# A change to a kernel

A Trainium2 kernel in Tile for eight cores. Each change is traced through the code before it is run; then its result is given, and at the end why.

## The inputs

From the reference program:

~~~python
kernel_name = 'mk_cond_resid_d4_seqx_r4_5e9815'
~~~

The reference program's inputs, by name, type and shape, before any split over the cores:

~~~text
x: bfloat16 [64, 64, 256]
cond_1024: bfloat16 [64, 256]
L0_cond_Wx: bfloat16 [256, 256]
L0_cond_Wh: bfloat16 [256, 256]
L0_cond_b: bfloat16 [256]
L1_cond_WQ_w: bfloat16 [256, 1024]
L1_cond_WQ_b: bfloat16 [1024]
L1_cond_WK_w: bfloat16 [256, 1024]
L1_cond_WK_b: bfloat16 [1024]
L1_cond_WV_w: bfloat16 [256, 1024]
L1_cond_WV_b: bfloat16 [1024]
L1_cond_WO_w: bfloat16 [1024, 256]
L1_cond_WO_b: bfloat16 [256]
L2_cond_Wx: bfloat16 [256, 1024]
L2_cond_Wh: bfloat16 [256, 1024]
L2_cond_b: bfloat16 [1024]
L3_cond_Wx: bfloat16 [256, 256]
L3_cond_Wh: bfloat16 [256, 256]
L3_cond_b: bfloat16 [256]
~~~

## The kernel

This version passes the check below. Lines that stand in the diff are not repeated here, as marked.

~~~python
from concourse import mybir
from concourse.masks import make_identity
F = mybir.dt.float32
B = mybir.dt.bfloat16
AF = mybir.ActivationFunctionType
OP = mybir.AluOpType
AX = mybir.AxisListType
T = 64
# ... lines 9 to 18 stand in the diff
def kernel(tc, ins, outs):
    nc = tc.nc
    pe, act, dve, pool, sp = nc.tensor, nc.scalar, nc.vector, nc.gpsimd, nc.sync
# ... lines 22 to 185 stand in the diff
                                mm(ps[:, cc_, 0:wd], w[:, k, c * 128:(c + 1) * 128], X1[:, k, ta:tb, :])
                        yield
                        for cc_ in range(2):
                            c = c2 * 2 + cc_
# ... lines 190 to 340 stand in the diff
                R = slice(0, nt * NB)
                X4 = wk.tile([128, 2, TB, NB], B, name="X4")[:, :, 0:nt, :]
                dve.tensor_tensor(X4, X3[:, :, t0:t1, :], H3[:, :, t0:t1, :], OP.add)
                px = pa.tile([128, 2, 128], B, name="pxo", tag="at")
                for c in range(2):
                    pe.transpose(px[R, c, :], X4[:, c, :, :].rearrange("p t n -> p (t n)"), I[:])
# ... lines 347 to 387 stand in the diff
                    s3i += 1
                nstep = 1 if t < 48 else 2
                if t == T - 1:
                    nstep = len(l3q)
                for _ in range(nstep):
                    if l3q:
                        l3_step(l3q.pop(0))
                        l3done += 1
# ... lines 396 to 409 stand in the diff
~~~

## The check

Each version is built for the chip and then run in the instruction-level simulator with its race detector on. The run must end, and the outputs must be finite and agree with the reference within bounds. A version can fail by a data race, a semaphore race, a deadlock, NaN or inf, wrong values, a read of memory that it has not written, or a refusal by the build. The simulator fills memory that was never written with NaN and refuses most reads of bytes that still belong to an earlier tile. Tile gives a tile its slot at its first write; tiles of one tag take their slots in the order in which the code first writes them, while other ready work may be reordered; a deadlock over slots is found when the kernel is built.

## Change 1, to the kernel above

~~~diff
--- before.py
+++ after.py
@@ -9,10 +9,10 @@
 NB = 8
 TB = 16
 NBLK = T // TB
-CB = TB * NB
 ABLK = [(0, 8), (8, 16), (16, 32), (32, 48), (48, 64)]
-OBLK = [(0, 16), (16, 32), (32, 48), (48, 56), (56, 60), (60, 64)]
+OBLK = [(0, 16), (16, 32), (32, 48), (48, 56), (56, 60), (60, 62), (62, 63), (63, 64)]
 S3 = [0, 8, 16, 24, 32, 40, 48, 52, 56, 58, 60, 61, 62, 63, 64]
+LEAD = 33
 def input_shard_spec():
     s = ("core_a", "core_b", "hbm")
     return {"x": (s, None, None), "cond_1024": (s, None)}
@@ -22,164 +22,186 @@
     out = outs[0]
     def mm(o, l, r, start=False):
         return pe.matmul(o, l, r, start=start, stop=True, skip_group_check=True)
+    def tn(ap):
+        return ap.rearrange("p c (t n) -> p c t n", n=NB)
     with (
         tc.tile_pool(name="cst", bufs=1) as cst,
         tc.tile_pool(name="wk", bufs=2) as wk,
         tc.psum_pool(name="pp", bufs=1) as pp,
-        tc.psum_pool(name="pa", bufs=2) as pa,
+        tc.psum_pool(name="pa", bufs=3) as pa,
     ):
         every = [cst.tile([128, 8, 256], B, name=f"every{b}") for b in range(len(OBLK))]
-        with tc.collective(replica_groups=[list(range(8))], shared_outs=[e[0:(b - a) * NB] for e, (a, b) in zip(every, OBLK)], sems=len(OBLK)) as cc:
+        with tc.collective(replica_groups=[list(range(8))], shared_outs=[e[0:(b - a) * NB] for e, (a, b) in zip(every, OBLK)],
+                           sems=len(OBLK)) as cc:
+            brow = cst.tile([128, 128], B, name="brow")
+            crow = cst.tile([128, 256], B, name="crow")
+            dve.memset(brow[:], 0.0)
+            dve.memset(crow[:], 0.0)
+            warm = cst.tile([128, 1], F, name="warm")
+            dve.memset(warm[:], 0.0)
             xr = cst.tile([128, NBLK, 256], B, name="xr")
             xv = ins["x"].rearrange("n (b t) d -> b t n d", b=NBLK)
-            for b in range(NBLK):
-                for tt in range(TB):
-                    pass
-            for b in range(NBLK):
+            def xload(b):
                 sp.dma_start(out=xr[:, b, :], in_=xv[b])
             def wload(eng, name, k, m):
                 w = cst.tile([128, k, m], B, name="w_" + name)
                 eng.dma_start(out=w[:], in_=ins[name].rearrange("(k p) m -> p k m", p=128))
                 return w
-            brow = cst.tile([128, 128], B, name="brow")
-            crow = cst.tile([128, 256], B, name="crow")
-            pool.memset(brow[:], 0.0)
-            pool.memset(crow[:], 0.0)
             boff = {}
             o = 0
-            W0x = wload(act, "L0_cond_Wx", 2, 256)
-            W0h = wload(act, "L0_cond_Wh", 2, 256)
             for nm, n in [("L0_cond_b", 2), ("L1_cond_WQ_b", 8), ("L1_cond_WK_b", 8), ("L1_cond_WV_b", 8),
                           ("L1_cond_WO_b", 2), ("L2_cond_b", 8), ("L3_cond_b", 2)]:
                 boff[nm] = o
-                sp.dma_start(out=brow[o:o + n, :], in_=ins[nm].rearrange("(c p) -> c p", p=128))
+                pool.dma_start(out=brow[o:o + n, :], in_=ins[nm].rearrange("(c p) -> c p", p=128))
                 o += n
-            sp.dma_start(out=crow[0:8, :], in_=ins["cond_1024"][:, :])
-            WK = wload(act, "L1_cond_WK_w", 2, 1024)
-            WQ = wload(sp, "L1_cond_WQ_w", 2, 1024)
-            WV = wload(act, "L1_cond_WV_w", 2, 1024)
+            xload(0)
+            W0x = wload(act, "L0_cond_Wx", 2, 256)
+            act.dma_start(out=crow[0:8, :], in_=ins["cond_1024"][:, :])
+            W0h = wload(sp, "L0_cond_Wh", 2, 256)
+            act.activation(warm[:], warm[:], AF.Sigmoid)
+            WK = wload(sp, "L1_cond_WK_w", 2, 1024)
+            WQ = wload(act, "L1_cond_WQ_w", 2, 1024)
+            xload(1)
+            WV = wload(sp, "L1_cond_WV_w", 2, 1024)
             WO = wload(sp, "L1_cond_WO_w", 8, 256)
             W2x = wload(sp, "L2_cond_Wx", 2, 1024)
-            W2h = wload(act, "L2_cond_Wh", 2, 1024)
+            W2h = wload(sp, "L2_cond_Wh", 2, 1024)
+            xload(2)
+            xload(3)
             W3x = wload(sp, "L3_cond_Wx", 2, 256)
-            W3h = wload(act, "L3_cond_Wh", 2, 256)
+            W3h = wload(sp, "L3_cond_Wh", 2, 256)
             I = cst.tile([128, 128], B, name="I")
             make_identity(nc, I[:])
             E2 = cst.tile([128, 2], B, name="E2")
             pool.memset(E2[:], 0.0)
             pool.memset(E2[0:64, 0:1], 0.125)
             pool.memset(E2[64:128, 1:2], 0.125)
-            maskf = cst.tile([128, 8], F, name="maskf")
             mt = cst.tile([128, TB, 8], F, name="mt")
             pool.memset(mt[:], 0.0)
             pool.affine_select(out=mt[:], in_=mt[:], compare_op=OP.not_equal, fill=1.0, base=0,
                                pattern=[[-8, TB], [-1, 8]], channel_multiplier=1)
-            dve.tensor_reduce(maskf[:], mt[:].rearrange("p t n -> p n t"), AX.X, OP.max)
+            maskf = cst.tile([128, 8], F, name="maskf")
+            Kb = cst.tile([128, 8, T + 2, NB], B, name="Kb")
+            pool.memset(Kb[:, :, 0, :], 0.0)
+            pool.memset(Kb[:, :, T + 1, :], 0.0)
+            avx = cst.tile([128, 8 * 130], B, name="avx")
+            pool.memset(avx[:], 0.0)
+            pbuf = [cst.tile([128, 128], B, name=f"pbuf{i}") for i in range(2)]
+            for q in pbuf:
+                pool.memset(q[:], 0.0)
+            D0 = [cst.tile([128, 16, 2], F, name=f"D0{i}") for i in range(2)]
+            for d in D0:
+                pool.memset(d[:], 0.0)
             Sel = cst.tile([128, 24, 2, 64], B, name="Sel")
             pool.memset(Sel[:], 0.0)
             pool.affine_select(out=Sel[:], in_=Sel[:], compare_op=OP.not_equal, fill=1.0, base=0,
                                pattern=[[-2, 24], [-1, 2], [0, 64]], channel_multiplier=1)
-            pbuf = [cst.tile([128, 128], B, name=f"pbuf{i}") for i in range(2)]
-            for q in pbuf:
-                pool.memset(q[:], 0.0)
             xT = cst.tile([128, 2, T, NB], B, name="xT")
             bc = cst.tile([128, 40], F, name="bc")
             bcb = cst.tile([128, 40], B, name="bcb")
             cT = cst.tile([128, 2, NB], B, name="cT")
-            for b in range(NBLK):
-                px = pa.tile([128, 2, CB], B, name="px", tag="at")
+            def xtrans(b):
+                px = pa.tile([128, 2, 128], B, name="px", tag="at")
                 for c in range(2):
                     pe.transpose(px[:, c, :], xr[:, b, c * 128:(c + 1) * 128], I[:])
-                dve.tensor_copy(xT[:, :, b * TB:(b + 1) * TB, :], px[:].rearrange("p c (t n) -> p c t n", n=NB))
-                if b == 0:
-                    pb = pa.tile([128, 128], B, name="pb", tag="at")
-                    pe.transpose(pb[:], brow[:], I[:])
-                    dve.tensor_copy(bcb[:], pb[:, 0:40])
-                    dve.tensor_copy(bc[:], pb[:, 0:40])
-                    pc = pa.tile([128, 2, 128], B, name="pc", tag="at")
-                    for c in range(2):
-                        pe.transpose(pc[:, c, :], crow[:, c * 128:(c + 1) * 128], I[:])
-                    dve.tensor_copy(cT[:], pc[:, :, 0:NB])
+                dve.tensor_copy(xT[:, :, b * TB:(b + 1) * TB, :], tn(px[:]))
+            xtrans(0)
+            pc = pa.tile([128, 2, 128], B, name="pc", tag="at")
+            for c in range(2):
+                pe.transpose(pc[:, c, :], crow[:, c * 128:(c + 1) * 128], I[:])
+            dve.tensor_copy(cT[:], pc[:, :, 0:NB])
+            pb = pa.tile([128, 128], B, name="pb", tag="at")
+            pe.transpose(pb[:], brow[:], I[:])
+            dve.tensor_copy(bcb[:], pb[:, 0:40])
+            dve.tensor_copy(bc[:], pb[:, 0:40])
+            dve.tensor_reduce(maskf[:], mt[:].rearrange("p t n -> p n t"), AX.X, OP.max)
             H0 = cst.tile([128, 2, T, NB], B, name="H0")
             X1 = cst.tile([128, 2, T, NB], B, name="X1")
-            Kb = cst.tile([128, 8, T + 2, NB], B, name="Kb")
             X2 = cst.tile([128, 2, T, NB], B, name="X2")
             H2 = cst.tile([128, 2, T, NB], B, name="H2")
             X3 = cst.tile([128, 2, T, NB], B, name="X3")
             H3 = cst.tile([128, 2, T, NB], B, name="H3")
-            pool.memset(Kb[:, :, 0, :], 0.0)
-            pool.memset(Kb[:, :, T + 1, :], 0.0)
-            D0 = [cst.tile([128, 16, 2], F, name=f"D0{i}") for i in range(2)]
-            for d in D0:
-                pool.memset(d[:], 0.0)
-            HALF = 32
-            P0 = None
-            def bias_bank(P, off):
-                mm(P[:].rearrange("p c t n -> p c (t n)"), I[:],
-                   bcb[:, off:off + 2].unsqueeze(2).broadcast_to([128, 2, HALF * NB]), start=True)
-            def l0_proj(P, h, t0, t1):
+            def bcast(off, n, w):
+                return bcb[:, off:off + n].unsqueeze(2).broadcast_to([128, n, w])
+            P03 = pp.tile([128, 4, 16 * NB], F, name="P03")
+            GFO = pp.tile([128, 4, 16 * NB], F, name="GFO")
+            GI = pp.tile([128, 2, 32 * NB], F, name="GI")
+            GG = pp.tile([128, 2, 32 * NB], F, name="GG")
+            CT = pp.tile([128, 2, 64], F, name="CT")
+            mm(P03[:, 0:2, :], I[:], bcast(boff["L0_cond_b"], 2, 128), start=True)
+            mm(P03[:, 2:4, :], I[:], bcast(boff["L3_cond_b"], 2, 128))
+            def ring(P, c0, nch, size, t0, t1):
+                s = (t0 % size) * NB
+                return P[:, c0:c0 + nch, s:s + (t1 - t0) * NB]
+            def reseed(P, c0, nch, size, t0, t1, off):
+                dve.tensor_copy(ring(P, c0, nch, size, t0, t1), bcast(off, nch, (t1 - t0) * NB))
+            def proj(P, c0, size, W, col, X, t0, t1):
                 for m in range(2):
                     for k in range(2):
-                        mm(P[:, m, t0 - h * HALF:t1 - h * HALF, :], W0x[:, k, m * 128:(m + 1) * 128], xT[:, k, t0:t1, :])
-            def l0_step(P, h, t):
+                        mm(ring(P, c0 + m, 1, size, t0, t1), W[:, k, col + m * 128:col + (m + 1) * 128], X[:, k, t0:t1, :])
+            def rec(P, c0, size, W, col, Hs, t):
                 for m in range(2):
                     for k in range(2):
-                        rhs = cT[:, k, :] if t == 0 else H0[:, k, t - 1, :]
-                        mm(P[:, m, t - h * HALF, :], W0h[:, k, m * 128:(m + 1) * 128], rhs)
-                act.activation(H0[:, :, t, :], P[:, :, t - h * HALF, :], AF.Tanh)
+                        mm(ring(P, c0 + m, 1, size, t, t + 1), W[:, k, col + m * 128:col + (m + 1) * 128],
+                           cT[:, k, :] if t == 0 else Hs[:, k, t - 1, :])
             def l0_gen():
-                for h in range(2):
-                    P0 = pp.tile([128, 2, HALF, NB], F, name="P0")
-                    bias_bank(P0, boff["L0_cond_b"])
-                    for t0 in range(h * HALF, (h + 1) * HALF, TB):
-                        l0_proj(P0, h, t0, t0 + TB)
-                        for t in range(t0, t0 + TB):
-                            l0_step(P0, h, t)
-                            yield t
+                for t in range(T):
+                    if t % 8 == 0:
+                        if t >= 16:
+                            reseed(P03, 0, 2, 16, t, t + 8, boff["L0_cond_b"])
+                        proj(P03, 0, 16, W0x, 0, xT, t, t + 8)
+                    rec(P03, 0, 16, W0h, 0, H0, t)
+                    act.activation(H0[:, :, t, :], ring(P03, 0, 2, 16, t, t + 1), AF.Tanh)
+                    yield t
             l0 = l0_gen()
             l0_done = [-1]
             def l0_until(t):
                 while l0_done[0] < min(t, T - 1):
                     l0_done[0] = next(l0)
             akx = cst.tile([128, 8, NB, 2], B, name="akx")
-            avx = cst.tile([128, 8, NB, 16], B, name="avx")
             Y = cst.tile([128, 256], B, name="Y")
-            pool.memset(akx[:], 0.0)
-            pool.memset(avx[:], 0.0)
-            for (w, bo, kind) in [(WK, boff["L1_cond_WK_b"], 0), (WV, boff["L1_cond_WV_b"], 1)]:
+            def a_setup_k():
                 pk = pa.tile([128, 8, NB], F, name="pk", tag="at")
+                mm(pk[:], I[:], bcast(boff["L1_cond_WK_b"], 8, NB), start=True)
                 for c in range(8):
                     for k in range(2):
-                        mm(pk[:, c, :], w[:, k, c * 128:(c + 1) * 128], cT[:, k, :], start=(k == 0))
+                        mm(pk[:, c, :], WK[:, k, c * 128:(c + 1) * 128], cT[:, k, :])
+                dve.tensor_tensor(akx[:].rearrange("p c n g -> p (c n) g"),
+                                  pk[:].rearrange("p c n -> p (c n)").unsqueeze(2).broadcast_to([128, 64, 2]),
+                                  E2[:].unsqueeze(1).broadcast_to([128, 64, 2]), OP.mult)
+            def a_setup_v():
+                pk = pa.tile([128, 8, NB], F, name="pk", tag="at")
+                mm(pk[:], I[:], bcast(boff["L1_cond_WV_b"], 8, NB), start=True)
                 for c in range(8):
-                    for g in range(2):
-                        sl = slice(g * 64, (g + 1) * 64)
-                        if kind == 0:
-                            dst = akx[sl, c, :, g]
-                        else:
-                            dst = avx[sl, c, :, 2 * c + g]
-                        dve.tensor_scalar(dst, pk[sl, c, :], bc[sl, bo + c:bo + c + 1], 0.125 if kind == 0 else 1.0, OP.add, OP.mult)
-            py = pa.tile([128, 256], F, name="py", tag="at")
-            for c in range(8):
-                mm(py[:], avx[:, c, :, :], WO[:, c, :], start=(c == 0))
-            dve.tensor_copy(Y[:], py[:])
+                    for k in range(2):
+                        mm(pk[:, c, :], WV[:, k, c * 128:(c + 1) * 128], cT[:, k, :])
+                for g in range(2):
+                    q = slice(g * 64, (g + 1) * 64)
+                    dst = avx[q, :].rearrange("p (c x) -> p c x", x=130)[:, :, 0:128].rearrange("p c (n h) -> p c n h", h=16)[:, :, :, g]
+                    dve.tensor_copy(dst, pk[q])
+                py = pa.tile([128, 256], F, name="py", tag="at")
+                for c in range(8):
+                    mm(py[:], avx[:, c * 128:(c + 1) * 128], WO[:, c, :], start=(c == 0))
+                dve.tensor_copy(Y[:], py[:])
             def attn_block(b):
                 t0, t1 = ABLK[b]
                 nt = t1 - t0
                 CB = nt * NB
+                R = slice(0, CB)
                 k0 = 0 if b == 0 else t0 + 1
                 k1 = min(t1 + 1, T)
-                dve.tensor_tensor(X1[:, :, k0:k1, :], xT[:, :, k0:k1, :], H0[:, :, k0:k1, :], OP.add)
-                yield
-                Qt = wk.tile([128, 8, TB * NB], B, name="Q")
-                Q = Qt[:, :, 0:CB]
                 kw = (k1 - k0) * NB
                 hv = pool if b >= 2 else dve
+                l0_until(k1 - 1)
+                dve.tensor_tensor(X1[:, :, k0:k1, :], xT[:, :, k0:k1, :], H0[:, :, k0:k1, :], OP.add)
+                yield
+                Q = wk.tile([128, 8, TB * NB], B, name="Q")[:, :, R]
+                prod = wk.tile([128, 3, 8, TB * NB], B, name="prod")[:, :, :, R]
                 for c2 in range(4):
+                    s2 = slice(2 * c2, 2 * c2 + 2)
                     for nm, w, bo, ta, tb, wd in [("psk", WK, "L1_cond_WK_b", k0, k1, kw), ("psq", WQ, "L1_cond_WQ_b", t0, t1, CB)]:
                         ps = pa.tile([128, 2, 256], F, name=nm, tag="at")
-                        o = boff[bo] + 2 * c2
-                        mm(ps[:, :, 0:wd], I[:], bcb[:, o:o + 2].unsqueeze(2).broadcast_to([128, 2, wd]), start=True)
+                        mm(ps[:, :, 0:wd], I[:], bcast(boff[bo] + 2 * c2, 2, wd), start=True)
                         for cc_ in range(2):
                             c = c2 * 2 + cc_
                             for k in range(2):
@@ -190,151 +212,139 @@
                             dst = Kb[:, c, k0 + 1:k1 + 1, :] if nm == "psk" else Q[:, c, :].rearrange("p (t n) -> p t n", n=NB)
                             act.activation(dst, ps[:, cc_, 0:wd].rearrange("p (t n) -> p t n", n=NB), AF.Copy)
                         yield
-                prod = wk.tile([128, 3, 8, TB * NB], B, name="prod")[:, :, :, 0:CB]
+                    for j in range(3):
+                        hv.tensor_tensor(tn(prod[:, j, s2, :]), tn(Q[:, s2, :]), Kb[:, s2, t0 + j:t1 + j, :], OP.mult)
+                    yield
+                if b == 0:
+                    a_setup_k()
                 S = pa.tile([128, 512], F, name="S", tag="at")
-                R = slice(0, CB)
                 Sj = S[R, 0:48].rearrange("p (j h) -> p j h", j=3)
                 Sa = S[R, 64:192].rearrange("p (n h) -> p n h", n=NB)
                 first = True
-                for c2 in range(4):
+                for c in range(8):
+                    mm(Sa[:, :, 2 * c:2 * c + 2], Q[:, c, :], akx[:, c, :, :], start=first)
+                    first = False
                     for j in range(3):
-                        hv.tensor_tensor(prod[:, j, 2 * c2:2 * c2 + 2, :].rearrange("p c (t n) -> p c t n", n=NB),
-                                         Q[:, 2 * c2:2 * c2 + 2, :].rearrange("p c (t n) -> p c t n", n=NB),
-                                         Kb[:, 2 * c2:2 * c2 + 2, t0 + j:t1 + j, :], OP.mult)
+                        mm(Sj[:, j, 2 * c:2 * c + 2], prod[:, j, c, :], E2[:])
+                    if c % 2:
                         yield
-                    for cc_ in range(2):
-                        c = 2 * c2 + cc_
-                        mm(Sa[:, :, 2 * c:2 * c + 2], Q[:, c, :], akx[:, c, :, :], start=first)
-                        first = False
-                        for j in range(3):
-                            mm(Sj[:, j, 2 * c:2 * c + 2], prod[:, j, c, :], E2[:])
-                    yield
                 SS = wk.tile([128, 4, 16], F, name="SS")[R]
                 sm = wk.tile([128, NB, 16], F, name="sm")[R]
                 mk = maskf[R].unsqueeze(2).broadcast_to([CB, NB, 16])
+                dve.tensor_tensor(sm, Sa, mk, OP.mult)
                 dve.tensor_copy(SS[:, 0:3, :], Sj)
-                dve.tensor_tensor(sm[:], Sa, mk, OP.mult)
-                yield
-                dve.tensor_reduce(SS[:, 3, :], sm[:].rearrange("p n h -> p h n"), AX.X, OP.add)
+                yield
+                dve.tensor_reduce(SS[:, 3, :], sm.rearrange("p n h -> p h n"), AX.X, OP.add)
                 mx = wk.tile([128, 16], F, name="mx")[R]
-                dve.tensor_reduce(mx[:], SS[:].rearrange("p j h -> p h j"), AX.X, OP.max)
+                dve.tensor_reduce(mx, SS.rearrange("p j h -> p h j"), AX.X, OP.max)
                 yield
                 sd = wk.tile([128, 4, 16], F, name="sd")[R]
-                dve.tensor_tensor(sd[:], SS[:], mx[:].unsqueeze(1).broadcast_to([CB, 4, 16]), OP.subtract)
+                dve.tensor_tensor(sd, SS, mx.unsqueeze(1).broadcast_to([CB, 4, 16]), OP.subtract)
                 e1 = wk.tile([128, 4, 16], F, name="e1")[R]
                 e2 = wk.tile([128, 4, 16], F, name="e2")[R]
-                act.activation(e1[:], sd[:], AF.Sigmoid)
-                act.activation(e2[:], sd[:], AF.Sigmoid, scale=-1.0)
-                yield
-                dve.reciprocal(e2[:], e2[:])
-                dve.tensor_tensor(e1[:], e1[:], e2[:], OP.mult)
+                act.activation(e2, sd, AF.Sigmoid, scale=-1.0)
+                act.activation(e1, sd, AF.Sigmoid)
+                yield
+                dve.reciprocal(e2, e2)
+                dve.tensor_tensor(e1, e1, e2, OP.mult)
                 yield
                 su = wk.tile([128, 16], F, name="su")[R]
-                dve.tensor_reduce(su[:], e1[:].rearrange("p j h -> p h j"), AX.X, OP.add)
-                dve.reciprocal(su[:], su[:])
+                dve.tensor_reduce(su, e1.rearrange("p j h -> p h j"), AX.X, OP.add)
+                dve.reciprocal(su, su)
                 p = pbuf[b % 2]
-                dve.tensor_tensor(p[R, 0:64].rearrange("p (j h) -> p j h", j=4), e1[:], su[:].unsqueeze(1).broadcast_to([CB, 4, 16]), OP.mult)
-                yield
-                pax = wk.tile([128, NB, 16], B, name="pax")[R]
-                dve.tensor_tensor(pax[:], p[R, 48:64].unsqueeze(1).broadcast_to([CB, NB, 16]), mk, OP.mult)
+                dve.tensor_tensor(p[R, 0:64].rearrange("p (j h) -> p j h", j=4), e1, su.unsqueeze(1).broadcast_to([CB, 4, 16]), OP.mult)
+                yield
                 ppt = pa.tile([128, 128], B, name="ppt", tag="at")
                 pe.transpose(ppt[:, R], p[R, :], I[R, R])
                 pT = wk.tile([128, 128], B, name="pT")
                 dve.tensor_copy(pT[:, R], ppt[:, R])
-                yield
-                ppa = pa.tile([128, 128], B, name="ppa", tag="at")
-                pe.transpose(ppa[:, R], pax[:].rearrange("p n h -> p (n h)"), I[R, R])
-                PA = wk.tile([128, 128], B, name="PA")
-                dve.tensor_copy(PA[:, R], ppa[:, R])
-                yield
-                V = wk.tile([128, 3, 8, TB * NB], B, name="V")[:, :, :, 0:CB]
-                att = wk.tile([128, 8, TB * NB], B, name="att")[:, :, 0:CB]
+                pax = wk.tile([128, NB, 16], B, name="pax")[R]
+                hv.tensor_tensor(pax, p[R, 48:64].unsqueeze(1).broadcast_to([CB, NB, 16]), mk, OP.mult)
+                yield
+                V = wk.tile([128, 3, 8, TB * NB], B, name="V")[:, :, :, R]
+                att = wk.tile([128, 8, TB * NB], B, name="att")[:, :, R]
                 for c2 in range(4):
                     s2 = slice(2 * c2, 2 * c2 + 2)
                     for j in range(3):
                         pv = pa.tile([128, 2, 128], F, name="pv", tag="at")
                         for cc_ in range(2):
                             c = 2 * c2 + cc_
-                            mm(pv[:, cc_, 0:CB], Sel[:, j * 8 + c, :, :].rearrange("p g d -> p (g d)"), pT[:, R], start=(cc_ == 0))
-                        dve.tensor_tensor(V[:, j, s2, :].rearrange("p c (t n) -> p c t n", n=NB),
-                                          pv[:, :, 0:CB].rearrange("p c (t n) -> p c t n", n=NB),
-                                          Kb[:, s2, t0 + j:t1 + j, :], OP.mult)
+                            mm(pv[:, cc_, R], Sel[:, j * 8 + c, :, :].rearrange("p g d -> p (g d)"), pT[:, R], start=(cc_ == 0))
+                        dve.tensor_tensor(tn(V[:, j, s2, :]), tn(pv[:, :, R]), Kb[:, s2, t0 + j:t1 + j, :], OP.mult)
                         if j == 1:
                             hv.tensor_tensor(att[:, s2, :], V[:, 0, s2, :], V[:, 1, s2, :], OP.add)
                         if j == 2:
                             hv.tensor_tensor(att[:, s2, :], att[:, s2, :], V[:, 2, s2, :], OP.add)
                         yield
+                if b == 0:
+                    a_setup_v()
+                ppa = pa.tile([128, 128], B, name="ppa", tag="at")
+                pe.transpose(ppa[:, R], pax.rearrange("p n h -> p (n h)"), I[R, R])
+                PA = wk.tile([128, 128], B, name="PA")
+                dve.tensor_copy(PA[:, R], ppa[:, R])
+                yield
                 po = pa.tile([128, 2, 128], F, name="po", tag="at")
+                mm(po[:, :, R], I[:], bcast(boff["L1_cond_WO_b"], 2, CB), start=True)
                 for m in range(2):
-                    mm(po[:, m, R], Y[:, m * 128:(m + 1) * 128], PA[:, R], start=(m == 0))
+                    mm(po[:, m, R], Y[:, m * 128:(m + 1) * 128], PA[:, R])
                 for c in range(8):
                     for m in range(2):
                         mm(po[:, m, R], WO[:, c, m * 128:(m + 1) * 128], att[:, c, :])
                     if c % 2 == 1:
                         yield
-                for m in range(2):
-                    ob = boff["L1_cond_WO_b"] + m
-                    dve.scalar_tensor_tensor(X2[:, m, t0:t1, :], po[:, m, R].rearrange("p (t n) -> p t n", n=NB), bc[:, ob:ob + 1],
-                                             X1[:, m, t0:t1, :], OP.add, OP.add)
-                yield
-            G = {}
+                dve.tensor_tensor(X2[:, :, t0:t1, :], tn(po[:, :, R]), X1[:, :, t0:t1, :], OP.add)
+                yield
+            BL2 = boff["L2_cond_b"]
             state = {}
-            def l2_proj(b):
-                t0, t1 = ABLK[b]
-                h = t0 // HALF
-                for gi, g in [(1, "f"), (0, "i"), (3, "g"), (2, "o")]:
-                    if t0 % HALF == 0:
-                        G[g] = pp.tile([128, 2, HALF, NB], F, name="G" + g)
-                        bias_bank(G[g], boff["L2_cond_b"] + 2 * gi)
-                    for m in range(2):
-                        for k in range(2):
-                            col = gi * 256 + m * 128
-                            mm(G[g][:, m, t0 - h * HALF:t1 - h * HALF, :], W2x[:, k, col:col + 128], X2[:, k, t0:t1, :])
+            def l2_unit(u):
+                t0, t1 = 8 * u, 8 * u + 8
+                if u == 0:
+                    mm(GFO[:], I[:], bcast(BL2 + 2, 4, 128), start=True)
+                    mm(GI[:], I[:], bcast(BL2 + 0, 2, 256), start=True)
+                    mm(GG[:], I[:], bcast(BL2 + 6, 2, 256), start=True)
+                if u >= 2:
+                    reseed(GFO, 0, 4, 16, t0, t1, BL2 + 2)
+                if u >= 4:
+                    reseed(GI, 0, 2, 32, t0, t1, BL2 + 0)
+                    reseed(GG, 0, 2, 32, t0, t1, BL2 + 6)
+                yield
+                for P, c0, size, gi in [(GFO, 0, 16, 1), (GI, 0, 32, 0), (GG, 0, 32, 3), (GFO, 2, 16, 2)]:
+                    proj(P, c0, size, W2x, gi * 256, X2, t0, t1)
                     yield
+            def un(ap):
+                return ap.rearrange("p (c n) -> p c n", c=2)
             def l2_step(t):
-                tl = t % HALF
-                gs = {}
                 D = D0[t % 2]
                 D1 = wk.tile([128, 16, 2], F, name="D1")
                 gf = wk.tile([128, 2, 8], F, name="gf")
                 go = wk.tile([128, 2, 8], F, name="go")
-                dst = {"f": (gf[:], AF.Sigmoid), "i": (D[:, :, 1].rearrange("p (c n) -> p c n", c=2), AF.Sigmoid),
-                       "g": (D1[:, :, 0].rearrange("p (c n) -> p c n", c=2), AF.Tanh), "o": (go[:], AF.Sigmoid)}
-                for gi, g in [(1, "f"), (0, "i"), (3, "g"), (2, "o")]:
-                    for m in range(2):
-                        for k in range(2):
-                            col = gi * 256 + m * 128
-                            rhs = cT[:, k, :] if t == 0 else H2[:, k, t - 1, :]
-                            mm(G[g][:, m, tl, :], W2h[:, k, col:col + 128], rhs)
-                    d, fn = dst[g]
-                    act.activation(d, G[g][:, :, tl, :], fn)
-                    if g == "f":
-                        if t == 0:
-                            dve.memset(D1[:, :, 1], 0.0)
-                        else:
-                            dve.tensor_tensor(D1[:, :, 1], gf[:].rearrange("p c n -> p (c n)"), state["c"][:, :, 1], OP.mult)
-                c = wk.tile([128, 16, 2], F, name="c")
-                dve.tensor_tensor_scan(c[:].rearrange("p u s -> p (u s)"), D[:].rearrange("p u s -> p (u s)"),
+                c_new = CT[:, t % 2, 0:32].rearrange("p (u s) -> p u s", s=2)
+                c_old = CT[:, (t + 1) % 2, 0:32].rearrange("p (u s) -> p u s", s=2)
+                tcn = CT[:, t % 2, 32:48]
+                rec(GFO, 0, 16, W2h, 256, H2, t)
+                act.activation(gf[:], ring(GFO, 0, 2, 16, t, t + 1), AF.Sigmoid)
+                if t == 0:
+                    dve.memset(D1[:, :, 1], 0.0)
+                else:
+                    dve.tensor_tensor(D1[:, :, 1], gf[:].rearrange("p c n -> p (c n)"), c_old[:, :, 1], OP.mult)
+                rec(GI, 0, 32, W2h, 0, H2, t)
+                act.activation(un(D[:, :, 1]), ring(GI, 0, 2, 32, t, t + 1), AF.Sigmoid)
+                rec(GG, 0, 32, W2h, 768, H2, t)
+                act.activation(un(D1[:, :, 0]), ring(GG, 0, 2, 32, t, t + 1), AF.Tanh)
+                rec(GFO, 2, 16, W2h, 512, H2, t)
+                act.activation(go[:], ring(GFO, 2, 2, 16, t, t + 1), AF.Sigmoid)
+                dve.tensor_tensor_scan(CT[:, t % 2, 0:32], D[:].rearrange("p u s -> p (u s)"),
                                        D1[:].rearrange("p u s -> p (u s)"), 0.0, OP.mult, OP.add)
-                state["c"] = c
-                tcn = wk.tile([128, 2, 8], F, name="tcn")
-                act.activation(tcn[:], c[:, :, 1].rearrange("p (c n) -> p c n", c=2), AF.Tanh)
-                dve.tensor_tensor(H2[:, :, t, :], go[:], tcn[:], OP.mult)
+                act.activation(tcn, c_new[:, :, 1], AF.Tanh)
+                dve.tensor_tensor(H2[:, :, t, :], go[:], un(tcn), OP.mult)
             def l3_proj(t0, t1):
-                if t0 % HALF == 0:
-                    G["3"] = pp.tile([128, 2, HALF, NB], F, name="P3")
-                    bias_bank(G["3"], boff["L3_cond_b"])
-                h = t0 // HALF
                 dve.tensor_tensor(X3[:, :, t0:t1, :], X2[:, :, t0:t1, :], H2[:, :, t0:t1, :], OP.add)
-                for m in range(2):
-                    for k in range(2):
-                        mm(G["3"][:, m, t0 - h * HALF:t1 - h * HALF, :], W3x[:, k, m * 128:(m + 1) * 128], X3[:, k, t0:t1, :])
+                if t0 >= 16:
+                    reseed(P03, 2, 2, 16, t0, t1, boff["L3_cond_b"])
+                proj(P03, 2, 16, W3x, 0, X3, t0, t1)
             def l3_step(t):
-                for m in range(2):
-                    for k in range(2):
-                        rhs = cT[:, k, :] if t == 0 else H3[:, k, t - 1, :]
-                        mm(G["3"][:, m, t % HALF, :], W3h[:, k, m * 128:(m + 1) * 128], rhs)
-                act.activation(H3[:, :, t, :], G["3"][:, :, t % HALF, :], AF.Tanh)
+                rec(P03, 2, 16, W3h, 0, H3, t)
+                act.activation(H3[:, :, t, :], ring(P03, 2, 2, 16, t, t + 1), AF.Tanh)
             def out_block(b):
                 t0, t1 = OBLK[b]
                 nt = t1 - t0
@@ -347,41 +357,50 @@
                 xo = wk.tile([128, 256], B, name="xo")
                 dve.tensor_copy(xo[R], px[R].rearrange("p c f -> p (c f)"))
                 cc.remote_dma_broadcast_einops(every[b][R], xo[R], remote_sem=cc.sems[b], repeat="R p f -> S p R f")
+            step = [-1]
             def attn_all(b):
                 yield from attn_block(b)
-                while ABLK[b][0] == HALF and step[0] < HALF:
-                    yield
-                yield from l2_proj(b)
-            step = [0]
+                for u in range(ABLK[b][0] // 8, ABLK[b][1] // 8):
+                    while step[0] < 8 * u - 8:
+                        yield "wait"
+                    yield from l2_unit(u)
             def drain(g):
                 for _ in g:
                     pass
             l0_until(ABLK[0][1])
             drain(attn_all(0))
+            xtrans(1)
             l0_until(ABLK[1][1])
+            xtrans(2)
+            xtrans(3)
             def bg_gen():
                 for b in range(1, len(ABLK)):
-                    for v in attn_all(b):
+                    for v in attn_block(b):
                         yield b
                     yield b
-            NP = 62
+            units = list(range(ABLK[0][1] // 8, T // 8))
             bg = bg_gen()
             cur = [1]
             def pull(n):
                 for _ in range(n):
                     cur[0] = next(bg, len(ABLK))
-            done_b = 0
+            def traced(t):
+                b = next(i for i, (a, e) in enumerate(ABLK) if a <= t < e)
+                return cur[0] > b
             s3i = 0
             l3q = []
             l3done = 0
             for t in range(T):
                 step[0] = t
-                for b, (a, e) in enumerate(ABLK):
-                    if t == a and b > 0:
-                        while cur[0] <= b and cur[0] < len(ABLK):
-                            pull(1)
+                if t % 8 == 0 and t > 0:
+                    while not traced(t):
+                        pull(1)
+                if units and 8 * units[0] == t:
+                    drain(l2_unit(units.pop(0)))
                 with tc.high_priority():
                     l2_step(t)
+                while units and traced(8 * units[0]) and 8 * units[0] - 9 <= t:
+                    drain(l2_unit(units.pop(0)))
                 if t + 1 == S3[s3i + 1]:
                     l3_proj(S3[s3i], S3[s3i + 1])
                     l3q += list(range(S3[s3i], S3[s3i + 1]))
@@ -396,14 +415,16 @@
                         for b, (a, e) in enumerate(OBLK):
                             if l3done == e:
                                 out_block(b)
-                l0_until(33 + t)
-                if t < 8:
-                    pull(8)
-                else:
-                    pull(4)
+                l0_until(LEAD + t)
+                pull(8 if t < 8 else 4)
+            ov = out.rearrange("(r n) t d -> r t n d", n=NB)
+            ot = out.rearrange("(r n) t d -> t n r d", n=NB)
             for b, (a, e) in enumerate(OBLK):
                 R = slice(0, (e - a) * NB)
                 cc.wait_inc(cc.sems[b], 16, acquire=[every[b][R]])
-                ov = out.rearrange("(r n) t d -> r t n d", n=NB)
-                for r in range(8):
-                    sp.dma_start(out=ov[r, a:e], in_=every[b][R, r, :])
+                if e - a < 8:
+                    for t in range(a, e):
+                        sp.dma_start(out=ot[t], in_=every[b][(t - a) * NB:(t - a + 1) * NB, :, :])
+                else:
+                    for r in range(8):
+                        sp.dma_start(out=ov[r, a:e], in_=every[b][R, r, :])
~~~

### Trace

1. The hunks, in order.
   - Constants: global `CB` goes, `OBLK` has 8 blocks (last ones 2, 1, 1 steps), `LEAD = 33`.
   - Pools: `pa` takes 3 buffers. `every` tiles and `sems` become 8.
   - Setup: DMA queues and memsets move; `xload`, `xtrans`, `warm` are new; `avx` is flat, 1040 wide.
   - PSUM: `P03`, `GFO`, `GI`, `GG`, `CT` replace the six half-sequence banks; `ring`, `reseed`, `proj`, `rec` index them.
   - Attention: `prod` moves into the projection loop; `a_setup_k/v` run inside block 0; the WO bias goes into `po`.
   - LSTM: state `c` and `tcn` move to PSUM `CT`. Loop: units of 8 steps. Tail: per-step output DMAs.

2. Space. `P03` and `GFO` are 4*128*4 = 2048 bytes, `GI` and `GG` 2*256*4 = 2048, `CT` 512 padded to one bank: 5 banks. `pa` has one tag "at", largest tile 2048 bytes, 3 slots: 8 banks, exactly what PSUM has. SBUF grows by two `every` tiles of 4096 bytes. The sum is roughly `every` 32 KiB, weights 28 KiB, sequences and `Kb` about 23 KiB, `Sel` 6 KiB and `wk` about 40 KiB, far under 208 KiB.

3. Seeding of `P03`. The first matmul, `start=True` on chunks 0:2, clears the bank's bits and writes the L0 bias. The second, on 2:4 without start, finds clear bits, overwrites and sets them. Could the second run first and lose its bits? Both need only `I`, `bcb` and the same slot, write one bank of one tile and stand in code order on one engine, so Tile keeps them in queue order. The Trainium skill's PSUM page gives this very idiom, `first_mm` only on the first matmul in the bank with disjoint columns. `GFO`, `GI`, `GG` are covered whole by their start matmul.

4. Reseeding. `dve.tensor_copy(ring(...), bcast(...))` writes fp32 into PSUM. The same page states that VectorE writes leave the bits as they were; they are set by the first seed, so the following `proj` and `rec` add to the new bias. No later `start=True` hits these banks.

5. Ring overlap, L0: at t=16 slots 0..7 are reseeded; steps 0..7 were read by the tanh earlier in the same generator. At t=56, slots 8..15 held steps 40..47, already read. Ring pieces start at multiples of 8, so none wraps.

6. Ring overlap, L3: `S3` pieces never cross a multiple of 16. At t=23, `l3_proj(16, 24)` overwrites steps 0..7; one pop per t from t=7 has traced steps 0..15. At t=51 the piece (48,52) overwrites 32..35; pops have reached 46. At t=63 the piece overwrites step 47, long popped.

7. Ring overlap, L2: unit u replaces unit u-2 in `GFO`, whose last step is 8u-9. The early path demands `8 * units[0] - 9 <= t`, after `l2_step(t)`; the path at t=8u is later still. `GI` and `GG` hold 4 units, a looser need. Unit 0 comes from `attn_all(0)`, where `-1 < -8` is false, so nothing spins. At t=8, `traced(8)` asks `cur[0] > 1`, true only once the generator has left block 1, so `X2` 8..15 is written first. For t=16, b=2 requires cur above 2. At exhaustion `next(bg, len(ABLK))` gives 5, above 4, so the loop ends.

8. Reads before writes. `xtrans(0)` supplies xT 0..15; `l0_until(8)` projects 0..7 and 8..15. Block 0 needs H0 to 8. `xtrans(1)` precedes `l0_until(16)`, which projects 16..23. `xtrans(2)` and `(3)` precede the loop. `X1` of block 1 reaches step 16, within block 1's xT. `Kb` block 0 reads slots 0..9: slot 0 is memset, 1..9 come from `psk`. Block 4 reads slot 65, memset.

9. `prod` now stands after both `psk` and `psq` for chunks `s2`, so its Q and Kb chunks are written. `hv` is pool only on SBUF operands; `pax` uses `p` and `maskf`, both SBUF. GPSIMD never touches PSUM.

10. `akx` loses its memset, but one `tensor_tensor` writes all [128, 64, 2]; E2's 0.125 or 0 does the group masking, and the bias was added in `pk`. `avx`: the written element is c*130 + n*16 + g = c*128 + n*16 + (2c+g), the diagonal head slot of chunk c. The largest is 910+112+1 = 1023, inside the chunk read `c*128:(c+1)*128`. The rest is zero from the pool memset. `a_setup_v` precedes the `po` of block 0, where `Y` is first read.

11. `po`: bias with start over both halves, then Y and WO accumulate; X2 adds X1. That replaces the scalar bias correctly. The shapes [128,1,64] against [128,8,8] differ in form, as `psk` already does with `ps[:, cc_, 0:wd]`; element counts agree.

12. LSTM cell. Is every operand legal? The scan reads `D`, `D1` in SBUF and writes fp32 PSUM. `D1` takes `gf` in SBUF and `c_old` in PSUM; H2 takes `go` in SBUF and `tcn` in PSUM: one PSUM input each. The pair gives g, then i*g + f*c, in column 1. At t=0 a memset replaces `c_old`. Gate rows: GFO seeds BL2+2..5 = f, o; columns 256 and 512 match. `CT` parity: t writes half t%2 and reads the other. ACT and DVE share this bank, as PE, ACT and DVE share `P03`; each is one tile, whose same-bank accesses by two engines Tile serializes.

13. Slots of "at". Could three slots cycle? Only one attention block is open at a time. `po` takes its slot with the bias, then waits on `att`, fed by earlier `pv` tiles. An `out_block` transpose depends on already traced blocks. No holder waits on a later tile.

14. Output. Row (t-a)*8+n of `every` holds [r, d]; `ot[t]` is n, r, d, matching [8, 8, 256]. `l3done` passes 62, 63 and 64 one at a time, so all eight `out_block` calls fire. The waits stay at 16 per own semaphore. Does a broadcast of 8 partitions still give 16? The count did not depend on 128, 64 or 32 rows before; the Trainium skill does not say how the remote broadcast splits 8. This stays a residual risk.

15. Leftover names: `HALF`, `bias_bank`, `G` and global `CB` have no remaining use in the printed lines; `attn_block` defines its own `CB`.

16. Weighing: no fault was followed to a failure. The riskiest access is DVE reseeding inside live accumulation banks, closed by the `8 * units[0] - 9 <= t` guard and by bits that DVE writes do not alter. The forecast is a pass, with the small broadcasts as the main doubt.

Verdict before the run: it passes the check (chance of passing: 80 in 100).

### Result

The version passed the check.

## Why change 1 passed

A near version read memory that it had not written, or went out of bounds:

~~~text
concourse.bass_interp.WorkerFailure: Worker process crashed during simulation: 2 (exit code 1), 7 (exit code 1)
Worker 2 raised RuntimeError: Attempt to read data for sbuf tensor H0_207 (id: 43) accessed memory that's partially uninitialized
(The other workers' errors are in this exception's `raised`, and on stderr.)
~~~

From that version to this one:

~~~diff
--- before.py
+++ after.py
@@ -193,4 +193,5 @@
                 kw = (k1 - k0) * NB
                 hv = pool if b >= 2 else dve
+                l0_until(k1 - 1)
                 dve.tensor_tensor(X1[:, :, k0:k1, :], xT[:, :, k0:k1, :], H0[:, :, k0:k1, :], OP.add)
                 yield
~~~

The tightest place is `X1`'s read of `H0[:, :, k0:k1, :]`, kept right by `l0_until(k1 - 1)` just before it.

`attn_block` yields 49 times and `bg_gen` adds one, so a block takes 50 pulls. Block 3, steps 32 to 48 with `k1 = 49`, reads H0 through step 48, and its `X1` comes at pull 101. The first eight steps make 64 pulls, then four follow per step, 96 by the end of t = 15, and the `traced(t)` loop at t = 16 forces pull 101. By then `l0_until(LEAD + t)` of t = 15 has traced H0 through 48, just enough. Block 4's `X1`, at pull 151 in t = 28, would need step 63 with only 61 traced. Steps 62 and 63 would be unwritten.

The near version lacks only that line; its message, a partially uninitialized read of `H0_207`, fits. By this count block 4 is the one that breaks; the message names no step.

The earlier kernel needed no such line. A block there took 62 pulls, four of them `l2_proj` yields, which put block 3's `X1` at pull 125, forced at the start of t = 16, where `l0_until(33 + t)` had likewise reached 48. Its `step[0] < HALF` wait held block 4 until H0 was complete.

The rule comes from the check's text and the message: memory must be written before it is read.

On a chip. No chip run of this version is shown, and a pass in the simulator leaves that open.

The trace in hindsight. Step 8 came nearest but stopped at "Block 0 needs H0 to 8" and block 1; H0 for blocks 2 to 4 was never compared with the pulls, and `l0_until(k1 - 1)` was never quoted, so the deciding risk went unclosed. Step 16's riskiest access, reseeding, is sound but not where the near version broke. Step 14's doubt about 8-partition broadcasts is settled: each of eight senders adds 2 to a push's semaphore, 16 in all. The pass also settles the slot use of step 13, since a deadlock over slots is found when the kernel is built.

To carry over. When a change removes yields or a wait from a background generator, recount at which step each block's first read is traced, and compare its last index with how far the producer has been driven, unless the read itself drives the producer.
